# A change to a kernel

A Trainium2 kernel in Tile. Each change is traced through the code before it is run; then its result is given, and at the end why.

## The inputs

From the reference program:

~~~python
kernel_name = 'mk_adj_preln_d4_adj_64_060e91'
~~~

The reference program's inputs, by name, type and shape:

~~~text
x: float32 [4096, 64]
adj: float32 [4096, 4096]
L0_gnn_W: float32 [64, 64]
L0_gnn_b: float32 [64]
L0_gnn_scale: float32 []
L0_gnn_Wq: float32 [64, 64]
L0_gnn_bq: float32 [64]
L0_gnn_scale_q: float32 []
L0_gnn_Wk: float32 [64, 64]
L0_gnn_bk: float32 [64]
L0_gnn_scale_k: float32 []
L0_gnn_att_bias: float32 []
L0_gnn_att_scale: float32 []
L1_gnn_weight: float32 [64, 64]
L1_gnn_bias: float32 [64]
L2_gnn_t: float32 [1]
L3_gnn_W: float32 [64, 128]
~~~

## The kernel

This version passes the check below. Parts that the changes do not touch are left out, as marked.

~~~python
import random
from collections import deque
from contextlib import ExitStack
from types import SimpleNamespace
import concourse.bass as bass
import concourse.tile as tile
from concourse import mybir
from concourse.masks import make_identity
from concourse._compat import with_exitstack
F32 = mybir.dt.float32
BF16 = mybir.dt.bfloat16
FP8 = mybir.dt.float8e4
# ... lines 13 to 20 left out
N = 4096
D = 64
P = 128
NT = N // P
IB = 512
NIB = N // IB
CI = IB // P
CG = 2
NG = NT // CG
# ... lines 30 to 35 left out
UP, STEP = 2.0**23, 2.0**11
# ... lines 37 to 50 left out
):
    nc = tc.nc
    cpool = ctx.enter_context(tc.tile_pool(name="const", bufs=1))
# ... lines 54 to 61 left out
    def more_in():
        for s in range(2):
            half = slice(s * D, (s + 1) * D)
# ... lines 65 to 73 left out
    nc.vector.memset(eps_up, EPS / UP / UP)
    ident = cpool.tile([P, P], F32, name="ident")
    make_identity(nc, ident)
    after = cpool.tile([P, P], BF16, name="after")
    beyond = cpool.tile([P, P], BF16, name="beyond")
    pair = cpool.tile([P, NIB // QUAD, NT], BF16, name="pair")
    apart = cpool.tile([P, NIB // QUAD, P], BF16, name="apart")
# ... lines 81 to 94 left out
    for n, unit in enumerate((UNIT, 1.0)):
        nc.vector.memset(level[0:D, n : n + 1], unit * STEP / UP)
        nc.vector.memset(level[D:P, n : n + 1], unit / UP)
# ... lines 98 to 100 left out
    def bc(col, r):
        return col.unsqueeze(2).to_broadcast([P, r, D])
    def over_rows(v, r):
        return v.unsqueeze(1).to_broadcast([P, r, v.shape[-1]])
    def model(general):
        sfx = "_g" if general else ""
        stack = ExitStack()
        def pool(name, bufs, on=stack, **kw):
            return on.enter_context(tc.tile_pool(name=name + sfx, bufs=bufs, **kw))
# ... lines 110 to 112 left out
        x_sb = main.tile([P, NT, D], F32, name="x_sb" + sfx)
        rdegs = main.tile([P, NT], F32, name="rdegs" + sfx)
        def rows_in(gr):
            r0, n = ROWS[gr]
            for r in range(r0, r0 + n, HR):
                rows = slice(r, r + HR)
                nc.sync.dma_start(out=x_sb[:, rows, :], in_=x[:, rows, :])
        rows_in(0)
        order0 = tuple(reversed(range(NIB)))
# ... lines 122 to 129 left out
        def load_masks(n):
            while n and not general and loaded[0] < len(todo) and todo[loaded[0]][0] in masks:
# ... lines 132 to 137 left out
        ATTS = 2 if general else 6
# ... lines 139 to 141 left out
        (nc.vector if general else nc.gpsimd).memset(apart_m.bitcast(I32), 0)
# ... lines 143 to 146 left out
        for ib in order0[:EARLY]:
            get_mask(mp0, ib)
        l0 = ExitStack()
        ck = None if general else pool("ck", 1, l0)
# ... lines 151 to 153 left out
        def rows_tile(name, tag, on=epi, bufs=1, dtype=F32):
            return on.tile([P, CI, D], dtype, tag=name, name=f"{name}{tag}{sfx}", bufs=bufs)
        def small(name, tag, on=epi, n=CI):
            return on.tile([P, n], F32, tag=name, name=f"{name}{tag}{sfx}")
        def evacuated(ib, acc, layer, scale=None, vector=False, third=False):
            on, bufs = (epi, 1) if third or layer == 0 else (evac, 2 if general else 1)
            asb = on.tile([P, IB], F32, tag="asb", name=f"asb{layer}_{ib}{sfx}", bufs=bufs)
            if scale is None:
                nc.scalar.copy(asb, acc)
            elif vector:
                nc.vector.tensor_scalar(asb, acc, scale, None, ALU.mult)
            elif isinstance(scale, float):
                nc.scalar.activation(asb, acc, AF.Copy, scale=scale)
            else:
                nc.scalar.activation(asb, acc, AF.Identity, scale=scale)
            return asb
        def turned(asb, b, tag):
            shape = (P, CI, P)
            if b is None:
# ... lines 173 to 179 left out
        def halves_added(to, asb, pt, scale=None):
            v = asb.rearrange("p (c i) -> p c i", c=CI)
            if scale is None:
                nc.scalar.copy(v, pt)
            else:
                for c in range(CI):
                    nc.scalar.activation(
                        v[:, c, :], pt[:, c, :], AF.Copy, scale=scale[:, c : c + 1]
                    )
            yield
            nc.gpsimd.tensor_tensor(to, v[:, :, 0:D], v[:, :, D:P], ALU.add)
            yield
        def split(h, s2, rows, steps=2):
            nc.gpsimd.tensor_scalar(s2[:, rows, 0, :], h, 1.0 / STEP, None, ALU.mult)
            for _ in range(steps):
                yield
            nc.vector.scalar_tensor_tensor(
                s2[:, rows, 1, :], s2[:, rows, 0, :], -STEP, h, ALU.mult, ALU.add
            )
        def rsqrt(v, tag, on=epi, n=CI, key=""):
            y, a = (small(f"rs_{a}{key}", tag, on, n) for a in "ya")
            nc.vector.tensor_scalar(
                y.bitcast(I32), v.bitcast(I32), -0.5, 1597463007.0, ALU.mult, ALU.add
            )
            for _ in range(3):
                nc.gpsimd.tensor_tensor(a, y, y, ALU.mult)
                nc.gpsimd.tensor_tensor(a, a, v, ALU.mult)
# ... lines 207 to 213 stand in the diff
                xr = x_sb[:, rows, :]
            if kept is not None:
                st = kept[0][:, rows]
            if sq is None:
                sq = rows_tile("sq", tag)
            if by_act:
                for c in range(CI):
                    nc.scalar.activation(
                        sq[:, c, :], xr[:, c, :], AF.Copy, scale=-1.0 / D,
                        accum_out=st[:, c : c + 1],
                    )
            else:
                nc.vector.tensor_reduce(st, xr, AX.X, ALU.add)
                nc.vector.tensor_scalar(st, st, -1.0 / D, None, ALU.mult)
            yield
            if xc is None:
                xc = rows_tile("xc", tag)
            nc.gpsimd.tensor_tensor(xc, xr, bc(st, CI), ALU.add)
            yield
            if by_act:
                for c in range(CI):
                    nc.scalar.activation(
                        sq[:, c, :], xc[:, c, :], AF.Square, accum_out=va[:, c : c + 1]
                    )
            else:
                nc.scalar.activation(sq, xc, AF.Square)
                yield
                nc.vector.tensor_reduce(va, sq, AX.X, ALU.add)
            if table:
                yield
                rs = small("rs", tag) if kept is None else kept[1][:, rows]
                nc.scalar.activation(
                    rs, va, AF.Sqrt, bias=eps if up == 1.0 else eps_up, scale=1.0 / D / up / up
                )
                yield
                nc.vector.reciprocal(rs, rs)
            else:
                nc.vector.tensor_scalar(va, va, 1.0 / D / up / up, EPS / up / up, ALU.mult, ALU.add)
                rs = rsqrt(va, tag)
                yield
# ... lines 254 to 260 stand in the diff
            return h
        jobs = deque()
        def push(job, lag):
            jobs.append([job, lag])
        def step():
            for job in list(jobs):
                if job[0] is not None and next(job[0], jobs) is jobs:
                    job[0] = None
                job[1] -= 1
                if job[1] > 0:
                    break
            while jobs and jobs[0][0] is None and jobs[0][1] <= 0:
                jobs.popleft()
        ready = {}
        def need(layer, t):
            while t // CI not in ready.setdefault(layer, set()):
                assert jobs
                step()
        def drain():
            while jobs:
                step()
        def block(ib):
            return slice(ib * CI, (ib + 1) * CI)
        def load(stream, ib, g, name):
# ... lines 285 to 287 left out
        checks = deque(() if general else range(NIB * NT))
# ... lines 289 to 299 left out
        def fetch(tiles):
# ... lines 301 to 304 left out
            if tiles == 2 and k % 2 == 0:
# ... lines 306 to 308 left out
                if at is None:
                    at = wide_pool[0].tile([P, CG, IB], F32, tag="ckw", name=f"ckw_{k}", bufs=WIDE)
                nc.sync.dma_start(out=at, in_=adjt[ib, t // CG])
            else:
                at = ck.tile([P, IB], F32, tag="ck", name=f"ck_{k}", bufs=CHECKED)
# ... lines 314 to 316 left out
        def check(tiles=1):
            for _ in range(1 if tiles == 1 else ahead[0] - len(fetched)):
                fetch(tiles)
            if fetched:
                k, at = fetched.popleft()
                nc.vector.scalar_tensor_tensor(
                    at, at, 0.0, at, ALU.not_equal, ALU.not_equal, accum_out=odd[:, made[0] : made[0] + 1]
                )
                made[0] += 1
# ... lines 326 to 335 left out
        if not general:
# ... lines 337 to 340 left out
        def bias_rows():
            v = vec[:, V_B : V_B + 3 * D]
            sel = pro.tile([P, 3], F32, name="sel" + sfx)
            high = pro.tile([P, 3 * D], BF16, name="high" + sfx)
# ... lines 345 to 349 left out
            for n in range(3):
                nc.gpsimd.tensor_copy(high, v if n == 0 else left)
                to = total if n == 0 else part
                nc.gpsimd.tensor_scalar(to, high, sel[:, n : n + 1], None, ALU.mult)
                if n:
                    nc.gpsimd.tensor_tensor(total, total, part, ALU.add)
                if n < 2:
                    nc.gpsimd.tensor_tensor(left, v if n == 0 else left, high, ALU.subtract)
            nc.gpsimd.tensor_copy(brow, total)
        class Listing:
# ... lines 360 to 371 left out
            def plan(self, names, lead):
# ... lines 373 to 376 left out
                where, order, last = {}, [], 0.0
                while able:
                    best = None
                    for part in able:
# ... lines 381 to 384 left out
                        if part.takes:
                            free = [(places[n], n) for n in part.takes if places[n] is not None]
# ... lines 387 to 390 left out
                        if best is None or t - lead[part.n] < best[0]:
                            best = t - lead[part.n], t, part, place
                    _, t, part, place = best
                    if place is not None:
# ... lines 395 to 399 left out
                    last = max(last, end)
                    if part.frees is not None:
# ... lines 402 to 410 left out
                return last, order, where
# ... lines 412 to 441 left out
        def before0(todo, gr, bias):
            v = SimpleNamespace()
            r0, R = ROWS[gr]
            HALF = range(R // HR)
# ... lines 446 to 449 left out
            def rows(u):
                return slice(r0 + u * HR, r0 + (u + 1) * HR)
            def of(u, n=1):
                return slice(u * HR * n, (u + 1) * HR * n)
# ... lines 454 to 457 left out
            def begin(_):
                v.st, v.va = numbers("st"), numbers("va")
                v.xc, v.sq = buffer("A", "xc", [P, R, D]), buffer("B", "sq", [P, R, D])
            def mean(u):
                def emit(_):
                    if u == 0:
                        begin(_)
                    nc.vector.tensor_reduce(v.st[:, of(u)], x_sb[:, rows(u), :], AX.X, ALU.add)
# ... lines 466 to 468 left out
            def centred(u):
                return lambda _: nc.vector.tensor_tensor(
                    v.xc[:, of(u), :], x_sb[:, rows(u), :], bc(v.st[:, of(u)], HR), ALU.add
# ... lines 472 to 476 left out
            def variance(u):
                return lambda _: nc.vector.tensor_reduce(
                    v.va[:, of(u)], v.sq[:, of(u), :], AX.X, ALU.add
                )
            def rooted(_):
                v.rs = numbers("rs")
                nc.scalar.activation(v.rs, v.va, AF.Sqrt, bias=eps, scale=1.0 / D)
            def inverted(_):
                nc.vector.reciprocal(v.rs, v.rs)
            def normed(u):
                return lambda _: nc.vector.scalar_tensor_tensor(
                    v.xc[:, of(u), :], v.xc[:, of(u), :], 0.0, bc(v.rs[:, of(u)], HR),
# ... lines 489 to 491 left out
            last = None
            for u in HALF:
                last = add("DVE", 0.68, mean(u), *([last] if last else []), at=at + 0.9 * u)
            last = add("DVE", 0.2, scaled, last)
            xc = [add("DVE", 0.65, centred(u), last) for u in HALF]
            sq = [add("ACT", 0.62, squared("sq", "xc", of(u)), xc[u]) for u in HALF]
            va = [add("DVE", 0.64, variance(u), sq[u]) for u in HALF]
            sq = add("ACT", 0.25, rooted, *va)
            tables.append(sq)
            rs = add("DVE", 0.2, inverted, sq)
            xn = [add("DVE", 0.65, normed(u), rs) for u in HALF]
# ... lines 503 to 513 left out
            def laid(to, u, name):
                def emit(_):
                    if to is None:
# ... lines 517 to 529 left out
            ht = across(lambda u: v.xc[:, of(u), :], "h", [[x] for x in xn], "ht")
            def product(frm, pairs, n, first, start, name):
                w = n * D
                sets = K if n == 1 else HK
                def emit(_):
                    if start:
                        v.ps = ppro.tile([P, CG, IB], F32, tag="ps", name=f"ps_{name}{gr}{sfx}")
                        for s in range(2):
                            half = slice(s * D, (s + 1) * D)
# ... lines 539 to 543 left out
                    for k, pair in pairs:
                        for s in range(2):
                            half = slice(s * D, (s + 1) * D)
# ... lines 547 to 553 left out
            for u in HALF:
                pairs = [(k, k) for k in range(u * HK, (u + 1) * HK)]
                hs.append(
                    add(
                        "PE", 1.3 if u == 0 else 1.05, product("ht", pairs, 1, W_L, u == 0, "h"), ht[u], *hs, bias,
# ... lines 559 to 561 left out
            def h_out(u):
                def emit(_):
                    if not hasattr(v, "t"):
                        v.t = buffer("A", "t", [P, 2, K, D])
                    k = slice(u * HK, (u + 1) * HK)
# ... lines 567 to 580 left out
            def squares(name, frm, buf, n, j):
                def emit(_):
                    if j == 0:
                        setattr(v, f"sq{name}", buffer(buf, f"sq{name}", [P, R * n, D]))
                    part = slice(j * HR, (j + 1) * HR)
                    nc.scalar.activation(
                        getattr(v, f"sq{name}")[:, part, :], getattr(v, frm + "f")[:, part, :],
# ... lines 588 to 603 left out
            def norms(name, n, j):
                def emit(_):
                    if j == 0:
                        setattr(v, f"rr{name}", numbers(f"rr{name}", n))
                    part = slice(j * HR, (j + 1) * HR)
                    nc.vector.tensor_reduce(
                        getattr(v, f"rr{name}")[:, part], getattr(v, f"sq{name}")[:, part, 1:D],
# ... lines 611 to 621 left out
            def factors(name, frm, buf, n, scales, frm_parts, waits):
# ... lines 623 to 635 left out
                sq, rr = [], []
                for j in range(n * len(HALF)):
                    sq.append(
                        add("ACT", 0.57, squares(name, frm, buf, n, j), sg, *waits, *sq[-1:])
                    )
                    rr.append(add("DVE", 0.62, norms(name, n, j), sq[-1], *rr[-1:]))
# ... lines 642 to 645 left out
            def h_rows(u):
                def emit(_):
                    k = slice(u * HK, (u + 1) * HK)
# ... lines 649 to 654 left out
            def h_times(u):
                def emit(_):
                    k = slice(u * HK, (u + 1) * HK)
# ... lines 658 to 682 left out
            def qk_rows(u, j, engine):
                def emit(_):
                    if j == 1 and u == 0:
                        v.kr = buffer("A", "kr", [P, R, D])
                    part = slice(u * 2 * HR, (u + 1) * 2 * HR)
# ... lines 688 to 695 left out
            def qk_times(u, j):
                def emit(_):
                    part = slice(u * 2 * HR, (u + 1) * 2 * HR)
# ... lines 699 to 717 left out
        def count_constants():
# ... lines 719 to 737 left out
            for q in range(QUAD):
                lanes = slice(q * NT, (q + 1) * NT)
# ... lines 740 to 745 left out
        def count_constants_2():
            own = float(MAX_NEIGH * 128)
            for q in range(QUAD):
                at = slice(q * NT, (q + 1) * NT)
                yield
                nc.scalar.activation(beyond[at, at], after[at, at], AF.Relu, scale=-1.0 / 128)
                for n in range(LANES):
                    to = slice(n * NT, (n + 1) * NT)
                    yield
                    nc.scalar.activation(later[at, to], beyond[at, at], AF.Copy, scale=-128.0)
            for m in range(NIB // QUAD * LANES):
                n = m % LANES
                at, to = (slice(a * NT, (a + 1) * NT) for a in (m, n))
# ... lines 759 to 769 left out
        stream0 = pool("stream0", 1, l0) if general else None
# ... lines 771 to 779 left out
        def queries_laid(ib, pt):
            qt = work.tile([P, IB], F32, tag="qt", name=f"qt_{ib}{sfx}", bufs=2)
# ... lines 782 to 797 left out
        def rows0(ib, asb):
# ... lines 799 to 806 left out
            yield from halves_added(sup, asb, pt)
            sq = rows_tile("sq", tag)
            nc.scalar.activation(sq, sup, AF.Square)
            yield
            inn = small("inn", tag)
            nc.vector.tensor_reduce(inn, sq, AX.X, ALU.add)
            nc.vector.scalar_tensor_tensor(inn, sq[:, :, 0], -2.0, inn, ALU.mult, ALU.add)
            nc.vector.scalar_tensor_tensor(inn, inn, -1.0, inn, ALU.mult, ALU.max)
            nc.vector.tensor_scalar(inn, inn, 1e-8, None, ALU.max)
            rs = rsqrt(inn, tag)
            nc.gpsimd.tensor_tensor(sup, sup, bc(rs, CI), ALU.mult)
            nc.gpsimd.tensor_tensor(x_sb[:, rows, :], x_sb[:, rows, :], sup, ALU.add)
# ... lines 819 to 822 left out
            h = yield from norm(rows, None, tag, False)
            yield from split(h, s2a, rows, 4 if ib < 2 else 2)
            ready.setdefault(1, set()).add(ib)
            nc.gpsimd.tensor_tensor(
                x_sb[:, rows, :], x_sb[:, rows, :], over_rows(bias1, CI), ALU.add
            )
        def scores(ib, g):
# ... lines 830 to 832 left out
            for c in range(CG):
                half = slice(c * D, (c + 1) * D)
# ... lines 835 to 838 left out
        def att_tile(ib, g):
            return work.tile(
                [P, CG, IB], F32, tag="att", name=f"att_{ib}_{g}{sfx}", bufs=ATTS
            )
        def sigmoids(ps, to=None):
            to = ps if to is None else to
            nc.scalar.activation(to, ps, AF.Sigmoid, bias=att_c, scale=att_a)
            return to
        def masked(ib, g, frm, att):
            mask = masks[ib][:, g * CG : (g + 1) * CG, :]
            if general:
# ... lines 850 to 854 left out
        def gather(acc, lhs, g, rhs, at):
            for c in range(CG):
                t = g * CG + c
                nc.tensor.matmul(
                    acc[c * D : (c + 1) * D, :], lhs[:, t, :], rhs[:, c, :],
                    start=(at == 0), stop=(at == NG - 1), skip_group_check=True,
                )
        def first_rows_and_block():
            listing = Listing()
            add = listing.add
            bias = add("POOL", 8.1, lambda _: bias_rows(), at=6.5)
            for n in range(0 if general else len(todo) * EARLY // NIB * 5 // 8):
                add("POOL", 0.56, lambda _: load_masks(1), at=2.2 * max(n - 5, 0))
            made = [before0(listing, gr, bias) for gr in range(len(ROWS))]
            table = add("ACT", 1.5, lambda _: nc.scalar.activation(tried, tried, AF.Sigmoid), *tables)
            for part in flats:
                part.after += (table,)
                table.then.append(part)
            v = SimpleNamespace(att=[], pt={}, acc=None, at=0)
            asked = {}
            last = NIB - 1
# ... lines 876 to 880 left out
            for ib in (last, last - 1):
# ... lines 882 to 888 left out
            def make_room(_):
                v.acc = pa0.tile([P, IB], F32, tag="pa", name=f"acc0_{last}{sfx}")
            room = add("PE", 0.0, make_room, asked[last], takes=("pa",))
            slots = tuple(f"att{n}" for n in range(ATTS))
            scored, spread = [], []
            for n, (ib, g) in enumerate(todo[: NG + 2]):
# ... lines 895 to 898 left out
                begun = n >= NG
# ... lines 900 to 903 left out
                def emit_masked(_, tile=tile):
                    masked(tile.ib, tile.g, tile.att, tile.att)
                    if tile.ib != last:
                        v.att.append((tile.ib, tile.g, tile.att))
                def emit_gather(_, tile=tile):
                    gather(v.acc, fb, tile.g, tile.att, v.at)
                    v.at += 1
                sc = add(
                    "PE", 0.88, emit_scores, ktd[u], asked[ib], *(scored if begun else ()),
                    takes=("pp0", "pp1"), form="scores",
                )
                sg = add(
                    "ACT", 1.2, emit_sigmoids, sc, *(spread if begun else ()), frees=sc,
# ... lines 917 to 919 left out
                if begun:
# ... lines 921 to 926 left out
            def fill(part):
                if part.engine != "PE" or v.filling is None:
# ... lines 929 to 941 left out
            return v.acc, v.att
        with tc.manual_schedule():
            acc, late = first_rows_and_block()
            push(rows0(order0[0], evacuated(order0[0], acc, 0)), 10)
# ... lines 946 to 950 left out
            if not general:
                push(count_constants(), 1)
# ... lines 953 to 956 left out
            sizes = [2] * 8 if general else [4] * 4
            first = [2] * 7 if general else [4, 4, 3, 3]
            sizes = first + (NIB - 2) * sizes + [0]
            k, done = NG + 2, NG
            LEAVING = {100: 3, 104: 2, 108: 1, 112: 0}
            for size in sizes:
                now = []
                for n, (ib, g) in enumerate(todo[k : k + size]):
# ... lines 965 to 974 left out
                    if k == 92 and not general:
                        push(count_constants_2(), 1)
                    if not general and k in LEAVING:
                        taken(LEAVING[k])
                    if k > 2 * NG and k % 8 in (0, 2, 4, 5, 7):
                        check()
                    on()
                for ib, g, att in late:
                    at = done % NG
                    if at == 0:
                        acc = pa0.tile([P, IB], F32, tag="pa", name=f"acc0_{ib}{sfx}")
                        if ib > 0:
                            asking = queries(ib - 1)
                    gather(acc, fb, g, att, at)
                    if at == NG - 1:
                        push(rows0(ib, evacuated(ib, acc, 0)), 10)
                    done += 1
                late = now
            edge[0] = True
            if len(checks) % 2:
                check()
            if general:
                drain()
        l0.close()
        s2b = s23 = None
        parts_b = pool("parts_b", 1)
        fa = parts_b.tile([P, NT, D], F32, name="fa" + sfx)
        kept = [parts_b.tile([P, NT], F32, name=f"kept{n}{sfx}") for n in range(2)]
        if not general:
            s23 = parts_b.tile([P, NT, 4, D], FP16, name="s23")
            s2b = s23[:, :, 0:2, :]
            wide_pool.append(pool("ck2", 1))
        evac = pool("evac", 1)
        apart_s = parts_b.tile([P, 2 * D], FP16, name="apart_s" + sfx)
        temps = pool("temps", 1)
        l1 = ExitStack()
        work1 = pool("work1", 1, l1)
        banks = pool("banks", 1, space=PSUM)
        def bank(b, name, shape=(P, IB)):
            return banks.tile(list(shape), F32, tag=f"bank{b}", name=name + sfx)
        COUNTS = (0, 1, 2, 5, 6)
        SUMS = (2, 5, 6, 0, 1)
        sums_begun = [0]
        def next_sum(layer, ib):
# ... lines 1019 to 1028 stand in the diff
            for _ in range(steps):
                yield
            pf = pm.tile([P, CI], F32, tag="pr", name="pf")
            nc.tensor.matmul(pf[0:1, 0:1], bad, one, start=True, stop=True)
            yield
            nc.vector.tensor_scalar(flag, pf[0:1, 0:1], 1.0, None, ALU.min)
        used, counting = set(), [True]
        def claim(what):
            while what in used:
                yield
            used.add(what)
        def turn_of_banks():
            if not counting[0]:
                return 4
            turns[0] += 1
            return COUNTS[(turns[0] - 1) % len(COUNTS)]
        def rows1(ib, asb):
            tag = f"1_{ib}"
            rows = block(ib)
            xr = x_sb[:, rows, :]
            yield
            yield from claim("bank")
            pt = pm.tile([P, CI, D], F32, tag="pr", name=f"pr{tag}{sfx}")
            for c in range(CI):
                nc.tensor.matmul(
                    pt[:, c, :], asb[:, c * P : (c + 1) * P], wln_sb[:, 0, :],
                    start=True, stop=True,
                )
            yield
            nc.vector.tensor_tensor(xr, xr, pt, ALU.add)
            yield
            used.discard("bank")
            h = fa[:, rows, :]
# ... lines 1062 to 1075 stand in the diff
            pt = pm.tile([P, CI, P], F32, tag="pr", name=f"ph_{ib}")
            for c in range(CI // 2):
                nc.tensor.transpose(
                    pt[:, c, :], h[:, 2 * c : 2 * c + 2, :].rearrange("p c d -> p (c d)"), ident
                )
            yield
            ht = temps.tile([P, CI // 2, P], F32, tag="ht", name=f"ht_{ib}")
            nc.scalar.copy(ht, pt[:, 0 : CI // 2, :])
            yield
            pn = [
                pm.tile([P, CI // 2, 2, D], F32, tag="pr", name=f"pn_{ib}_0"),
                bank(turn_of_banks(), f"pn_{ib}_1", (P, CI // 2, 2, D)),
            ]
            v = temps.tile([P, CI, D], F32, tag="two", name=f"v2_{ib}")
            for c in range(CI):
                half = slice(c % 2 * D, (c % 2 + 1) * D)
                nc.tensor.matmul(
                    pn[c % 2][:, c // 2, :, :].rearrange("p s d -> p (s d)"),
                    ht[half, c // 2, :],
                    wln_sb[half, 1:3, :].rearrange("p s d -> p (s d)"), start=True, stop=True,
                )
            for n in (1, 0):
                nc.scalar.copy(h[:, n::2, :], pn[n][:, :, 0, :])
                nc.scalar.copy(v[:, n::2, :], pn[n][:, :, 1, :])
            yield
            used.discard("bank")
            yield from split(v, s23[:, :, 2:4, :], rows)
            used.discard("rows")
            ready.setdefault(2, set()).add(ib)
        def chunks_counted(quad, meanwhile):
            pc = bank(3 + quad, f"many{quad}")
            for t in range(NT):
                for q in range(QUAD):
                    nc.tensor.matmul(
                        pc[q * NT : (q + 1) * NT, :], lane[:, NT - 1 - t : 2 * NT - 1 - t],
                        masks[quad * QUAD + q][:, t, :],
# ... lines 1112 to 1119 left out
        def weights_scaled():
# ... lines 1121 to 1129 left out
            bound, steps, turn = (small(f"wn_{a}", "", work1, 1) for a in ("b", "s", "t"))
# ... lines 1131 to 1133 left out
            nc.vector.tensor_scalar(
                steps.bitcast(I32), bound.bitcast(I32), 1.0 / EXP, 0.0, ALU.mult, ALU.add
            )
            nc.vector.tensor_scalar(
                turn.bitcast(I32), steps.bitcast(I32), -EXP, 278.0 * EXP, ALU.mult, ALU.add
            )
            nc.vector.tensor_scalar(
                turn_v.bitcast(I32), steps.bitcast(I32), EXP, -EXP, ALU.mult, ALU.add
            )
            nc.vector.tensor_scalar(wn, wn, turn, None, ALU.mult)
        def degrees_of(quad):
# ... lines 1145 to 1151 left out
            rows = slice(quad * QUAD * CI, (quad + 1) * QUAD * CI)
            to = rdegs[:, rows].rearrange("p (s c) -> p s c", s=QUAD)
            nc.vector.tensor_scalar(to, pd.rearrange("p c s -> p s c"), 1.0, None, ALU.max)
            nc.vector.reciprocal(rdegs[:, rows], rdegs[:, rows])
            nc.vector.tensor_scalar(rdegs[:, rows], rdegs[:, rows], turn_v, None, ALU.mult)
# ... lines 1157 to 1164 left out
        def numbered(quad):
# ... lines 1166 to 1181 left out
            for q in range(QUAD):
                rows = slice(q * NT, (q + 1) * NT)
# ... lines 1184 to 1190 left out
            for n in range(LANES):
                nc.sync.dma_start(
                    out=apart_s[n * NT : (n + 1) * NT, :],
                    in_=s2a[KEPT + n : KEPT + n + 1, :, :, :].rearrange("p t k d -> p t (k d)"),
                )
        def counted(units):
            cnts = []
            for ib, t in units:
                cnt = bank(COUNTS[turns[0] % len(COUNTS)], f"cnt_{ib}_{t}")
                turns[0] += 1
                by, what = after, masks[ib][:, max(t, 0), :]
                if t < 0:
                    by, what = apart[:, ib // QUAD, :], apart_m[:, ib % QUAD, :]
                nc.tensor.matmul(cnt, by, what, start=True, stop=True, skip_group_check=True)
                cnts.append(cnt)
            for cnt, (ib, t) in zip(cnts, units):
                if t < 0:
                    lanes = slice(ib % QUAD * NT, (ib % QUAD + 1) * NT)
                    nc.tensor.matmul(
                        cnt, later[lanes, :], many[ib // QUAD][lanes, :],
                        start=False, stop=True, skip_group_check=True,
                    )
            return cnts
        def weights(units, cnts, k):
# ... lines 1215 to 1221 stand in the diff
                ws.append(w.bitcast(BF16))
            return ws
        with tc.manual_schedule():
            accs = {}
            def products(units, ws):
                for (ib, t), w in zip(units, ws):
                    if t == NT - 1:
                        accs[ib] = bank(3 + ib % 2, f"acc1_{ib}")
                    need(1, max(t, 0))
                    nc.tensor.matmul(
                        accs[ib], apart_s if t < 0 else both(s2a, t), w,
                        start=(t == NT - 1), stop=False, skip_group_check=True,
                    )
                    if t < 0:
                        push(rows1(ib, evacuated(ib, accs[ib], 1, level[:, 0:1], False, ib % 2)), 5)
                        if general:
                            drain()
            def giving(blocks):
                for ib in blocks:
                    yield
                    given_back(ib)
            bank(COUNTS[-1], "unused")
            nc.gpsimd.memset(apart_s[LANES * NT : P, :], 0.0)
# ... lines 1245 to 1247 left out
            if general:
                all_taken(range(QUAD))
            scaling = iter(()) if general else weights_scaled()
            scaled = lambda: next(scaling, None)
            wide = lambda: check(2)
            for _ in range(ahead[0]):
                fetch(2)
            chunks_counted(0, {
                0: wide, 2: scaled, 8: wide, 12: lambda: all_taken(range(QUAD, NIB)),
                20: scaled, 28: scaled,
            })
            chunks_counted(1, {4: lambda: numbered(0), 16: wide, 24: wide})
            if general:
                drain()
                numbered(1)
            else:
                for quad in range(NIB // QUAD):
                    push(degrees_of(quad), 3)
            late, k, moved = None, 0, False
            for blocks in GROUPS:
                units = [(ib, t) for t in reversed(range(-1, NT)) for ib in blocks]
                for at in range(0, len(units), CI):
                    now = units[at : at + CI]
                    cnts = counted(now)
                    ws = weights(now, cnts, k)
# ... lines 1273 to 1279 stand in the diff
                    if k == 4 and not general:
                        numbered(1)
                    if not moved and len(ready.get(1, ())) == NIB:
                        features_apart()
                        moved = True
                assert moved
                if not general:
                    push(giving(blocks), 2)
            products(*late)
        l1.close()
        l2 = ExitStack()
        stream2 = own_sb = v_sb3 = None
        if general:
            epi2 = pool("epi2", 1, l2)
            stream2 = pool("stream2", 2, l2)
            own_sb = epi2.tile([P, NT, D], F32, name="own" + sfx)
            v_sb3 = epi2.tile([P, NT, D], F32, name="v3" + sfx)
        SKEW = 4
        summed, beats = [0], [0]
        def beat():
            step()
            beats[0] += 1
            if beats[0] % 2:
                check(2)
        flag, any_odd = None, []
        LEAD, SPLIT, PAIR = 6, 24, 2
        BANKS = (2, 5, 6, 0, 1, 3, 4)
        def pair_begun(n):
            return bank(BANKS[n % len(BANKS)], f"acc23_{n}", (P, PAIR, 4, D))
        def both_layers(acc, tile, t, to):
            ib, c = divmod(tile, CI)
            need(2, t)
            nc.tensor.matmul(
                acc[:, to, :, :].rearrange("p k d -> p (k d)"),
                masks[ib][:, t, c * P : (c + 1) * P],
                s23[:, t, :, :].rearrange("p k d -> p (k d)"),
                start=(t == 0 and to == 0), stop=(t == NT - 1), skip_group_check=True,
            )
            summed[0] += 1
            if summed[0] % 8 == 0:
                beat()
        def last_rows(acc, tiles, tag, last):
            n = len(tiles)
            rows = slice(tiles[0], tiles[0] + n)
            xr = x_sb[:, rows, :]
            h, xm, y = (
                ends.tile([P, n, D], F32, tag=a, name=f"{a}_{tag}", bufs=2) for a in ("h", "xm", "y")
            )
            high, agg = (
                ends.tile([P, n, 2, D], F32, tag=a, name=f"{a}_{tag}", bufs=2)
                for a in ("high", "agg")
            )
            inn = ends.tile([P, n], F32, tag="inn", name=f"inn_{tag}", bufs=2)
            for j, t in enumerate(tiles):
                nc.scalar.activation(
                    h[:, j, :], x_sb[:, t, :], AF.Relu,
                    bias=kept[0][:, t : t + 1], scale=kept[1][:, t : t + 1],
                )
            nc.scalar.activation(high, acc[:, 0:n, 0::2, :], AF.Copy, scale=STEP / UP)
            nc.gpsimd.tensor_scalar(xm, h, -0.1 / UP, None, ALU.mult)
            nc.gpsimd.tensor_tensor(xm, xm, xr, ALU.add)
            if not last:
                yield
            nc.vector.scalar_tensor_tensor(
                agg, acc[:, 0:n, 1::2, :], 1.0 / UP, high, ALU.mult, ALU.add
            )
            if not last:
                yield
            for j, t in enumerate(tiles):
                nc.vector.scalar_tensor_tensor(
                    high[:, j, 0, :], agg[:, j, 0, :], -0.01 / UP, h[:, j, :],
                    ALU.mult, ALU.mult, accum_out=inn[:, j : j + 1],
                )
                nc.vector.scalar_tensor_tensor(
                    y[:, j, :], agg[:, j, 1, :], rdegs[:, t : t + 1], fa[:, t, :],
                    ALU.mult, ALU.add,
                )
            nc.vector.tensor_scalar(inn, inn, 1.0, None, ALU.add)
            nc.vector.scalar_tensor_tensor(y, y, 0.0, xm, ALU.max, ALU.add)
            if not last:
                yield
            for j in range(n):
                nc.scalar.activation(y[:, j, :], y[:, j, :], AF.Identity, bias=inn[:, j : j + 1])
            if not last:
                yield
            (nc.scalar if last else nc.gpsimd).dma_start(out=out[:, rows, :], in_=y)
        def both_summed():
            nonlocal flag
            begun = {}
            for n in range(SPLIT + SKEW * (LEAD - 1)):
                for p in range(LEAD):
                    t = n - SKEW * p
                    if t == 0:
                        begun[p] = pair_begun(p)
                    if 0 <= t < SPLIT:
                        for j in range(PAIR):
                            both_layers(begun[p], p * PAIR + j, t, j)
            pairs = NT // PAIR
            for p in range(pairs):
                tiles = [p * PAIR + j for j in range(PAIR)]
                if p < pairs - 1:
                    acc = begun[p] if p in begun else pair_begun(p)
                    for t in range(SPLIT if p in begun else 0, NT):
                        for j in range(PAIR):
                            both_layers(acc, tiles[j], t, j)
                    push(last_rows(acc, tiles, p, False), 3)
                else:
                    for j in range(PAIR):
                        acc = pair_begun(p + j)
                        for t in range(NT):
                            both_layers(acc, tiles[j], t, 0)
                        if j == 0:
                            any_odd.append(nc.values_load(flag[0:1, 0:1], min_val=0, max_val=1))
                        push(last_rows(acc, tiles[j : j + 1], f"{p}_{j}", j > 0), 3)
                if p == pairs - 5:
                    flag = cpool.tile([1, 1], I32, name="flag")
                    push(flagged(flag), 1)
            drain()
        if not general:
            with tc.manual_schedule():
                for n in range(2):
                    free = q_sb[:, n * NT // 2 : (n + 1) * NT // 2, :]
                    more.append(free.rearrange("p (c a) d -> p c (a d)", c=CG))
                ahead[0], counting[0] = 4, False
                ends = pool("ends", 1, l2)
                both_summed()
            l2.close()
            stack.close()
            return any_odd
        def sums(layer, rows32, done):
            for ib in range(NIB):
                acc = next_sum(layer, ib)
                for g in range(NG):
                    gather(acc, rows32, g, load(stream2, ib, g, f"at{layer}"), g)
                done(ib, acc)
                drain()
        sums_level = 1.0 / UP
        def rows2(ib, acc):
            tag = f"2_{ib}"
            rows = block(ib)
            xr, h = x_sb[:, rows, :], fa[:, rows, :]
            nc.vector.scalar_tensor_tensor(xr, h, -0.1 / UP, xr, ALU.mult, ALU.add)
            asb = evacuated(ib, acc, 2, sums_level, third=ib % 3 == 2)
# ... lines 1423 to 1427 left out
            yield from halves_added(prod, asb, pt)
            nc.vector.tensor_tensor(prod, prod, h, ALU.mult)
            yield
            outer = small("inn", tag)
            nc.vector.tensor_reduce(outer, prod, AX.X, ALU.add)
            nc.vector.tensor_scalar(outer, outer, -0.01 / UP, 1.0, ALU.mult, ALU.add)
            yield
            nc.gpsimd.tensor_tensor(xr, xr, bc(outer, CI), ALU.add)
# ... lines 1436 to 1438 left out
            yield from norm(rows, h3, tag, True, 1.0, True)
# ... lines 1440 to 1452 left out
            for c in range(CI):
                s, k = c % 2, c // 2
                half = slice(s * D, (s + 1) * D)
# ... lines 1456 to 1465 left out
        def rows3(ib, acc):
            tag = f"3_{ib}"
            rows = block(ib)
            late = ib == NIB - 2
            asb = evacuated(ib, acc, 3, sums_level, third=ib % 3 == 2)
            yield
            if not late:
# ... lines 1473 to 1476 left out
            yield from halves_added(y, asb, pt, rdegs[:, rows])
            own = own_sb[:, rows, :]
            (nc.vector if late else nc.gpsimd).tensor_tensor(y, y, own, ALU.add)
            if not late:
                yield
            nc.vector.scalar_tensor_tensor(y, y, 0.0, x_sb[:, rows, :], ALU.max, ALU.add)
            (nc.scalar if late else nc.gpsimd).dma_start(out=out[:, rows, :], in_=y)
        def degrees(ib):
# ... lines 1485 to 1494 left out
            to = rdegs[:, block(ib)]
# ... lines 1496 to 1498 left out
        with tc.manual_schedule():
            def done2(ib, acc):
                push(rows2(ib, acc), 6)
            def done3(ib, acc):
                push(rows3(ib, acc), 4)
            sums(2, fa, done2)
            for ib in range(NIB):
# ... lines 1506 to 1518 left out
):
    import numpy as np
    import concourse.bacc as bacc
    from concourse.bass_utils import run_bass_kernel_spmd
# ... lines 1523 to 1532 left out
    arrays = {
        "x_dram": arr(x).reshape(NT, P, D).transpose(1, 0, 2),
        "adjt_dram": arr(adj).reshape(NIB, IB, NG, CG, P).transpose(0, 2, 4, 3, 1),
# ... lines 1536 to 1557 left out
~~~

## The check

Each version is built for the chip and then run in the instruction-level simulator with its race detector on. The run must end, and the outputs must be finite and agree with the reference within bounds. A version can fail by a data race, a semaphore race, a deadlock, NaN or inf, wrong values, a read of memory that it has not written, or a refusal by the build. The simulator fills memory that was never written with NaN and refuses most reads of bytes that still belong to an earlier tile. Tile gives a tile its slot at its first write; tiles of one tag take their slots in the order in which the code first writes them, while other ready work may be reordered; a deadlock over slots is found when the kernel is built.

## Change 1, to the kernel above

~~~diff
--- before.py
+++ after.py
@@ -207,7 +207,7 @@
                 nc.gpsimd.tensor_scalar(a, a, -0.5, 1.5, ALU.mult, ALU.add)
                 nc.gpsimd.tensor_tensor(y, y, a, ALU.mult)
             return y
-        def norm(rows, h, tag, table, up=UP, by_act=False, xr=None, kept=None, sq=None):
+        def norm(rows, h, tag, table, up=UP, by_act=False, xr=None, kept=None, sq=None, pool=False):
             st, va = small("st", tag), small("va", tag)
             xc = xr
             if xr is None:
@@ -254,7 +254,11 @@
                 yield
                 yield
             h = xc if h is None else h
-            nc.vector.scalar_tensor_tensor(h, xc, 0.0, bc(rs, CI), ALU.max, ALU.mult)
+            if pool:
+                nc.gpsimd.tensor_scalar(h, xc, 0.0, None, ALU.max)
+                nc.gpsimd.tensor_tensor(h, h, bc(rs, CI), ALU.mult)
+            else:
+                nc.vector.scalar_tensor_tensor(h, xc, 0.0, bc(rs, CI), ALU.max, ALU.mult)
             if kept is not None:
                 nc.gpsimd.tensor_tensor(st, st, rs, ALU.mult)
             yield
@@ -1019,10 +1023,8 @@
             sums_begun[0] += 1
             return bank(SUMS[(sums_begun[0] - 1) % len(SUMS)], f"acc{layer}_{ib}")
         def flagged(flag):
-            steps = 7
+            steps = 7 if general else 4
             while checks or fetched:
-                check(2)
-                steps = max(steps - 1, 3)
                 yield
             bad = small("bad", "")[:, 0:1]
             nc.vector.tensor_reduce(bad, odd, AX.X, ALU.add)
@@ -1062,14 +1064,18 @@
             if general:
                 yield from norm(rows, h, tag, True)
                 return
-            yield from norm(rows, h, tag, True, kept=kept)
+            early, late = ib < NIB - 4, ib >= NIB - 2
+            yield from norm(rows, h, tag, True, kept=kept, pool=early)
             yield from split(h, s2b, rows)
             yield
-            nc.vector.scalar_tensor_tensor(h, h, -0.1 / UP, xr, ALU.mult, ALU.add)
-            yield
-            late = ib >= NIB - 2
+            if early:
+                nc.gpsimd.tensor_scalar(h, h, -0.1 / UP, None, ALU.mult)
+                nc.gpsimd.tensor_tensor(h, h, xr, ALU.add)
+            else:
+                nc.vector.scalar_tensor_tensor(h, h, -0.1 / UP, xr, ALU.mult, ALU.add)
+            yield
             scratch = s23[:, rows, 2:4, :].rearrange("p t k d -> p t (k d)").bitcast(F32)
-            yield from norm(rows, h, f"3_{ib}", True, 1.0, late, h, sq=scratch)
+            yield from norm(rows, h, f"3_{ib}", True, 1.0, late, h, sq=scratch, pool=early)
             yield
             yield from claim("rows")
             yield from claim("bank")
@@ -1215,7 +1221,7 @@
             ws = []
             for s, (cnt, (ib, t)) in enumerate(zip(cnts, units)):
                 w = work1.tile([P, IB], I16, tag=f"w{s}", name=f"w_{ib}_{t}{sfx}", bufs=2)
-                if s == 3 or (s == 1 and k % 5 == 1):
+                if s == 3 or (s == 1 and k % 4 == 1):
                     nc.vector.tensor_scalar(w, cnt, 0.0, None, ALU.max)
                 else:
                     nc.scalar.activation(w, cnt, AF.Relu)
@@ -1273,7 +1279,7 @@
                     if late is not None:
                         products(*late)
                     late = now, ws
-                    if k % 5 % 2 == 0 and k >= 4:
+                    if k % 2 == 0 and k >= 4:
                         check(2)
                     k += 1
                     step()
~~~

### Trace

1. Inventory, in diff order.
   - `norm` gains `pool=False`.
   - The last relu-and-scale of `norm` becomes, for `pool`, a GpSimd `tensor_scalar` and a GpSimd `tensor_tensor` on `h`, `xc` and `rs`, all SBUF.
   - `flagged` loses `check(2)`, and its step count becomes a fixed 4 off the general path.
   - `rows1` passes `pool=early` for blocks 0 to 3 and forms `h*(-0.1/UP)+xr` there in two GpSimd instructions. `late` is only moved up.
   - `weights` sends `s == 1` to VectorE when `k % 4 == 1`, tag `w1`.
   - The layer 1 loop calls `check(2)` on `k % 2 == 0` in place of `k % 5 % 2 == 0`.

2. Is the GpSimd form legal and equal? `h` is a slice of `fa`, `xc` is an SBUF tile, and `rs` is `kept[1][:, rows]` or a small tile. None is in PSUM, which GpSimd cannot reach. max(xc,0), then times rs, is the same value as before. The second call has `xr=h`, so `xc` and `h` are the same bytes; an elementwise max with equal addresses, then an in-place multiply, reads nothing already overwritten. `bc(rs, CI)` has shape [128,4,64], matching `h`.

3. Who orders the two GpSimd instructions? Both cover the same 128 partitions, so each Q7 core reads only its own 16, but it is Tile's wait that orders them. Their accesses to `h` are visible tile accesses as well. The later `split(h, ...)` on GpSimd and VectorE takes the same dependency on `h` as before. `nc.gpsimd.tensor_tensor(st, st, rs, ALU.mult)` follows, and `rs` was written before by `nc.vector.reciprocal(rs, rs)`.

4. The `-0.1/UP` part: `h` is scaled after `split` has read it, so the write comes after those reads in code order. `xr` is `x_sb[:, rows, :]`, written by the earlier `tensor_tensor(xr, xr, pt, ALU.add)`. `late` was needed only at the second `norm` and is now assigned earlier. This closes.

5. `weights`: `cnt` is in PSUM and either VectorE or ScalarE may read it; both branches write the same I16 `w`. The share changes from one trip in five to one in four, and `bufs=2` is unchanged. No new operand.

6. The removed `check(2)`. Question: do the remaining callers finish `checks` before `flag` is needed? `checks` starts with NIB*NT = 8*32 = 256 tiles. In layer 0, `check()` runs for `k > 32` and k%8 in {0,2,4,5,7}. k goes from 18 by 4+4+3+3+24*4 = 110 to 128. Over 33..128 that is 12*5 = 60; if k is tested before its increment it is 59, and `if len(checks) % 2: check()` makes it 60. The increment line and any prefetch are left out. 196 tiles remain, and an even start with `CG = 2` gives 98 wide checks.

7. Layer 1. `chunks_counted` calls `wide` at t = 0 and 8, then 16 and 24: 4 checks. The line of `GROUPS` is left out, but `bank(3 + ib % 2, ...)` holds at most two open blocks, one of each parity. Pairs have 66 units, 17 trips of 4, so 68 trips in all, k = 0..67.
   - Before: k%5 in {0,2,4} from 4 on: k=4, 36 in 5..64, then 65 and 67, making 39. 98-4-39 = 55 remain.
   - After: even k in 4..66: 32. 98-4-32 = 62 remain.
   - Were every group a single block, 8*9 = 72 trips would give 34 and leave 60.

8. The last phase. `both_layers` increments `summed`; each 8 calls make a `beat`, and odd beats run `check(2)` after `step()`. Each check pops one entry, whatever `ahead[0] = 4` fetched. `flagged` is pushed after p = 11, at 12*64 = 768 calls, beat 96, when 48 checks have run. `last_rows` ahead of it has lag 3, so its first advance is beat 99.
   - Before: 7 remain at beat 96. Beat 97 leaves 6, and steps 99 to 102 with beats 99 and 101 bring that to 0. Beat 103 leaves the loop, three yields follow, the matmul is issued at 106 and `flag` is written at 107.
   - After: 14 remain with one pop per two beats, so the last pop is at beat 48*2+27 = 123.

9. When is `flag` read? At p = 15, j = 0, after tile 30: 31*32 = 992 calls, beat 124. There `nc.values_load(flag[0:1, 0:1], ...)` is issued. At beat 124 `flagged` has only just found `checks` and `fetched` empty and issued its `tensor_reduce`; beats 125 to 127 pass the other yields, beat 128 issues the matmul to `pf`, and the write `nc.vector.tensor_scalar(flag, pf[0:1, 0:1], ...)` comes in `drain()`. The read is issued before any write of `flag`, and a dependency reaches only to earlier writers.

10. Does a kinder count rescue it? With single-block groups the last pop is at beat 119, the loop is left at 120, yields run through 123, the matmul is at 124 and the write at 125: still one beat late. `write beat = 2m + 5 <= 124` requires m <= 59 remaining checks. Extra `step()` calls in `need` come when features are missing and pop no check. Prefetched single tiles left in `fetched` would raise m, since each takes a whole `check(2)`. Only checks in left-out lines could lower it.

11. Could `drain()` loop for ever instead? All 128 beats make 64 checks, above 62, so `flagged` does leave its loop. No endless build follows from these counts.

12. Weighing. The arithmetic and engine moves close. The removed `check(2)` combined with fewer layer 1 checks puts the only write of `flag` after `values_load` in issue order, on every schedule. `flag` is a fresh `cpool` tile, so the load meets bytes never written. The forecast is a failure by a read of unwritten memory; the uncertainty is in left-out check calls, as the margin is only a few checks.

Verdict before the run: it reads memory that it has not written, or goes out of bounds (chance of passing: 35 in 100).

### Result

The version read memory that it had not written, or went out of bounds.

~~~text
RuntimeError: Attempt to read data for sbuf tensor flag_6030 (id: 871) accessed memory that's uninitialized
~~~

## Trying a fix

Steps 8 and 9 found this: `flag_6030` (id 871) is the tile `flag`, loaded by `nc.values_load` at beat 124 before `flagged` writes it. The removed `check(2)` is the fault, so it returns; the thinner layer 1 checks stay.

~~~diff
--- before.py
+++ after.py
@@ -1026,4 +1026,5 @@
             steps = 7 if general else 4
             while checks or fetched:
+                check(2)
                 yield
             bad = small("bad", "")[:, 0:1]
~~~

With 14 checks left at beat 96, `flagged` pops one per beat from 99 and odd beats pop another. The last goes at 107, the loop is left at 108, four yields follow, the matmul comes at 112 and the write at 113, well before the load at 124. The check was there in the passing version, now with 62 late checks. Single tiles left in `fetched` would add few beats. A fault in the GpSimd moves could still be hidden, but their operands close. Chance of passing: 88 in 100.

The patched version passed the check.

The run confirms that the restored `check(2)` puts the write of `flag` ahead of its load; it was not run on a chip. It cures the fault by order of issue, and gives up only the removal of that call. The forecast's 14 remaining checks and beat 113 rest on left-out lines, `GROUPS` among them. More checks in the layer 1 loop were another place to mend.

## Why change 1 failed

A dependency reaches only writers issued before the reader, so `values_load` is ordered behind the write of `flag` only if the code issues that write first. Before the change the fuller layer 1 checks, with the extra pop in each step of `flagged`, gave that order with beats to spare. No line enforces it: it rests on counts, in the patched version too. On a chip (not run) the load would take whatever bytes the slot held as the answer to whether any odd entry exists, so the harm is real.

The trace in hindsight. The forecast was right, and by the true cause. Steps 7 to 9 decided it. Recounted, the 60, 39, 32, 55 and 62, the old write at beat 107 and the bound of 59 all hold. Steps 6, 7 and 10 rest on left-out lines: the increment of `k` in layer 0, and `GROUPS`. The failing run settles that no hidden check rescued the order. By these counts neither edit alone breaks it: with 55 left and no check in `flagged` the write would come at beat 115, and with 62 left and the check kept it comes at beat 113. So the removed `check(2)`, which the try calls the fault, is only half of it: the fault is the two edits together. The second of these cases is the patched version, and it passed, which also shows that no fault the check can see was hidden behind the first in the GpSimd moves.

To carry over. When a change thins out the calls that drain a work queue, recount the beat at which the job waiting on that queue issues its write, and compare it with the fixed place in the code where the result is loaded.
